# A change to a kernel

A Trainium2 kernel in Tile. Each change is traced through the code before it is run; then its result is given, and at the end why.

## The inputs

From the reference program:

~~~python
kernel_name = 'mk_conv_attn_hybrid_d2_conv_nhwc96_2d6478'
~~~

The reference program's inputs, by name, type and shape:

~~~text
x: float32 [32, 56, 56, 96]
L0_conv_Wr: float32 [96, 4]
L0_conv_br: float32 [4]
L0_conv_Wpw: float32 [4, 96, 384]
L0_conv_bpw: float32 [4, 384]
L0_conv_Wdw: float32 [4, 3, 3, 384]
L0_conv_bdw: float32 [4, 384]
L0_conv_Wpwl: float32 [4, 384, 96]
L0_conv_bpwl: float32 [4, 96]
L0_conv_g1: float32 [384]
L0_conv_b1: float32 [384]
L0_conv_m1: float32 [384]
L0_conv_v1: float32 [384]
L0_conv_g2: float32 [384]
L0_conv_b2: float32 [384]
L0_conv_m2: float32 [384]
L0_conv_v2: float32 [384]
L0_conv_g3: float32 [96]
L0_conv_b3: float32 [96]
L0_conv_m3: float32 [96]
L0_conv_v3: float32 [96]
L1_attn_w1: float32 [192, 96]
L1_attn_bn1_gamma: float32 [192]
L1_attn_bn1_beta: float32 [192]
L1_attn_bn1_mean: float32 [192]
L1_attn_bn1_var: float32 [192]
L1_attn_r: float32 [192, 192]
L1_attn_i: float32 [192, 192]
L1_attn_rb: float32 [192]
L1_attn_ib: float32 [192]
L1_attn_w2: float32 [96, 192]
L1_attn_bn2_gamma: float32 [96]
L1_attn_bn2_beta: float32 [96]
L1_attn_bn2_mean: float32 [96]
L1_attn_bn2_var: float32 [96]
L1_ffn_W1: float32 [384, 96]
L1_ffn_b1: float32 [384]
L1_ffn_W2: float32 [96, 384]
L1_ffn_b2: float32 [96]
~~~

## The kernel

This version passes the check below. Parts that the changes do not touch are left out, as marked.

~~~python
from contextlib import ExitStack
import numpy as np
import concourse.bass as bass
import concourse.tile as tile
from concourse import mybir
from concourse._compat import with_exitstack
from concourse.masks import make_identity
F32 = mybir.dt.float32
F16 = mybir.dt.float16
E5M2 = mybir.dt.float8e5
AF = mybir.ActivationFunctionType
ALU = mybir.AluOpType
AX = mybir.AxisListType
NE = 4
C = 96
M = 384
NC3 = M // 128
S = 56
N = S * S
CH = 192
K1 = S // 2 + 1
NQ = S // 2
PA = 4 * K1
SP64 = 64
KR = 2 * K1
PB = 2 * S
NS = 4
SW = S // NS
SQ = SW // 2
FWD = [(0, 8), (8, 8), (16, 8), (24, 4)]
T = SW * S
TH = T // 2
BW = 8
TB = BW * S
G = 4
WAVES = (
    (((0, 0), (0, 1), (0, 2), (0, 3)), ((1, 0), (1, 1), (1, 2), (1, 3))),
    (((0, 4), (0, 5), (0, 6), (1, 6)),),
)
ON_VECTOR = (((2, 0, 4),), ((2, 4, 3), (1, 4, 2)))
TURN = {at: q for p in WAVES for wave in p for q, at in enumerate(wave)}
NPE = 2
GK = 8
NX1 = 4
GROUPS = [(0, 16), (16, 13)]
NKIND = 3
NSTK = 9 * NC3 + 2 * NC3 + 1
NMIX = NSTK + NPE * (G - 1)
EPS_CONV = 1e-3
EPS_ATTN = 1e-5
EPS_LN = 1e-5
ROWS = {}
_at = 0
for _name, _n in [
    ("g1", M), ("v1", M), ("g3", C), ("v3", C), ("ag", CH), ("ab", CH), ("am", CH), ("av", CH),
    ("cg", C), ("cv", C), ("br", NE),
]:
    ROWS[_name] = (_at, _at + _n)
    _at += _n
NROWS = _at
VECS = {}
_at = 0
for _name, _n in [
    ("g1", 3), ("b1", 3), ("m1", 3), ("v1", 3), ("g2", 3), ("b2", 3), ("m2", 3), ("v2", 3),
    ("g3", 1), ("b3", 1), ("m3", 1), ("v3", 1), ("cg", 1), ("cb", 1), ("cm", 1), ("cv", 1),
    ("rd", 2), ("id", 2), ("rb", 2), ("ib", 2), ("fb1", 3), ("fb2", 1),
]:
    VECS[_name] = (_at, _at + _n)
    _at += _n
NVECS = _at
PE, DVE, ACT, POOL, SP = "PE", "DVE", "ACT", "POOL", "SP"
class Stream:
    def __init__(self, name, priority, gen, ready):
        self.name, self.priority, self.gen, self.ready = name, priority, gen, ready
        self.engine, self.after, self.takes = None, (), {}
    def wants(self, asked):
        if isinstance(asked, str):
            asked = (asked,)
        self.engine = asked[0]
        self.after = list(asked[1]) if len(asked) > 1 else []
        takes = asked[2] if len(asked) > 2 else ()
        if isinstance(takes, int):
            takes = ("ps",) * takes
        elif isinstance(takes, str):
            takes = (takes,)
        self.takes = {tag: takes.count(tag) for tag in takes}
class Plan:
    TAIL = {PE: 0.2, DVE: 0.12, ACT: 0.14, POOL: 0.1, SP: 0.0}
    SLACK = {PE: 0.05, DVE: 0.2, ACT: 0.1, POOL: 1.2, SP: 0.0}
    def __init__(self, **buffers):
        self.free = dict.fromkeys((PE, DVE, ACT, POOL, SP), 0.0)
        self.now = self.ready = 0.0
        self.events = {}
        self.streams = []
        self.buffers = {tag: [0.0] * n for tag, n in buffers.items()}
        self.busy = dict.fromkeys(self.free, 0.0)
        self.port = {DVE: (0.0, 0.0), POOL: (0.0, 0.0)}
        self.gap = (0.0, 0.0)
    def tick(self, engine, us, port=False):
        start = max(self.free[engine], self.ready)
        if port:
            lo, hi = self.port[POOL if engine == DVE else DVE]
            if lo <= start < hi:
                start = hi
            self.port[engine] = (start, start + us)
        self.free[engine] = start + us
        self.now = max(self.now, start + us + self.TAIL[engine])
        self.busy[engine] += us
    def done(self, *key, late=0.0):
        self.events[key] = self.now + late
    def release(self, tag="ps", at=None):
        self.buffers[tag].append(self.now if at is None else at)
        self.buffers[tag].sort()
    def release_after(self, n, used):
        used.append(self.now)
        if len(used) == n:
            self.release(at=max(used))
    def idle(self):
        (lo, hi), self.gap = self.gap, (0.0, 0.0)
        return hi - lo
    def spawn(self, name, priority, gen):
        stream = Stream(name, priority, gen, self.now)
        self.streams.append(stream)
        self._advance(stream)
    def _advance(self, stream):
        engine = stream.engine
        try:
            stream.wants(next(stream.gen))
        except StopIteration:
            self.streams.remove(stream)
        same = engine == stream.engine and engine != DVE
        stream.ready = self.free[engine] if same else self.now
    def run(self):
        while self.streams:
            best = None
            for stream in self.streams:
                if any(len(self.buffers[tag]) < n for tag, n in stream.takes.items()):
                    continue
                ready = stream.ready
                missing = False
                for key in stream.after:
                    at = self.events.get(key)
                    if at is None:
                        missing = True
                        break
                    ready = max(ready, at)
                if missing:
                    continue
                for tag, n in stream.takes.items():
                    ready = max(ready, self.buffers[tag][n - 1])
                at = max(ready, self.free[stream.engine] + self.SLACK[stream.engine])
                key = (at, stream.priority, ready)
                if best is None or key < best[0]:
                    best = key, ready, stream
            if best is None:
                raise RuntimeError(
                    "no stream can go on: "
                    + "; ".join(
                        f"{s.name} {[k for k in s.after if k not in self.events]} {s.takes}"
                        for s in self.streams
                    )
                )
            _, ready, stream = best
            has = self.free[PE]
            for tag, n in stream.takes.items():
                has = max(has, self.buffers[tag][n - 1])
                del self.buffers[tag][:n]
            self.gap = (has, ready) if stream.engine == PE else (0.0, 0.0)
            self.now = self.ready = ready
            self._advance(stream)
def _size(ap):
    return int(np.prod(ap.shape[1:]))
class Engine:
    def __init__(self, plan, engine, namespace, port=False):
        self.plan, self.engine, self.namespace, self.port = plan, engine, namespace, port
        self.loaded = []
    @property
    def behind(self):
        self.plan.ready = max(self.plan.ready, self.plan.now)
        return self
# ... lines 181 to 228 left out
):
    nc = tc.nc
    NB = x.shape[0]
    plan = None
    cp = ctx.enter_context(tc.tile_pool(name="const", bufs=1))
    psp = ctx.enter_context(tc.tile_pool(name="ps", bufs=4, space=bass.MemoryType.PSUM))
    dram = ctx.enter_context(tc.tile_pool(name="dram", bufs=2, space=bass.MemoryType.DRAM))
    def const(shape, dt, name):
        return cp.tile(shape, dt, tag=name, name=name)
    def psum(name):
        ps = psp.tile([128, 1024], F32, tag="ps", name=name)
        if plan is not None:
            for _ in range(min(40, int((plan.idle() - 0.3) / 0.19))):
                nc.tensor.matmul(ps[:PB, 0:PB], dftb_s, dftb_s, start=True, stop=True)
        return ps
    xpad = [const([C, (S + 2) * S], F32, f"x_{i}") for i in range(2)]
    xs = [xpad[b % 2][:, S : S + N] for b in range(NB)]
# ... lines 246 to 251 left out
    mixp = ctx.enter_context(tc.tile_pool(name="mix", bufs=2))
    prep = tc.tile_pool(name="prep", bufs=1)
    pp = prep.__enter__()
    row_s = pp.tile([128, NROWS], F32, tag="row_s", name="row_s")
# ... lines 256 to 272 left out
    f1 = pp.tile([C, M], F32, tag="f1", name="f1")
    nc.sync.dma_start(f1, fw1t)
    f2 = pp.tile([128, NC3, C], F32, tag="f2", name="f2")
    nc.sync.dma_start(f2, fw2t)
    w2_s = const([128, NKIND, 2, C], F32, "w2_s")
    nc.gpsimd.memset(w2_s, 0.0)
    nl_s = const([128, 4, NKIND], F32, "nl_s")
    lo = VECS["rd"][0]
    in_vecs = vecs[:, lo : lo + 8].rearrange("p (n h) -> p n h", h=2)
    for kind in range(NKIND):
        at = 128 * kind
# ... lines 284 to 299 left out
        at = SP64 * r + 8
# ... lines 301 to 303 left out
    ones = const([C, 128], F32, "ones")
# ... lines 305 to 307 left out
    def vec(name):
        lo, hi = VECS[name]
        return vec_s[:, lo:hi]
    def turned(q):
        return (slice(32 * q, 128), slice(0, 128 - 32 * q)), (slice(0, 32 * q), slice(128 - 32 * q, 128))
# ... lines 313 to 318 left out
    dc = const([128, 2, 2], F32, "dc")
    nrd = const([128, NKIND], F32, "nrd")
# ... lines 321 to 325 left out
    def row(name, p=128):
        lo, hi = ROWS[name]
        return row_s[:p, lo:hi]
    def bn_scale(to, gamma, var, eps):
        nc.vector.tensor_scalar_add(to, var, eps)
        nc.scalar.activation(to, to, AF.Sqrt)
        nc.vector.reciprocal(to, to)
        nc.vector.tensor_mul(to, to, gamma)
# ... lines 334 to 337 left out
    s1row = pp.tile([C, M], F32, tag="s1row", name="s1row")
    bn_scale(s1row, row("g1", C), row("v1", C), EPS_CONV)
    s3row = pp.tile([128, C], F32, tag="s3row", name="s3row")
    bn_scale(s3row, row("g3"), row("v3"), EPS_CONV)
    sarow = pp.tile([128, CH], F32, tag="sarow", name="sarow")
    bn_scale(sarow, row("ag"), row("av"), EPS_ATTN)
    scrow = pp.tile([128, C], F32, tag="scrow", name="scrow")
# ... lines 345 to 349 left out
    for kind in range(NKIND):
        for j in range(2):
            nc.vector.tensor_mul(w2_s[:, kind, j, :], w2_s[:, kind, j, :], scrow)
    mean_m = pp.tile([C, C], F32, tag="mean_m", name="mean_m")
    nc.gpsimd.memset(mean_m, 1.0 / C)
    center_m = pp.tile([C, C], F32, tag="center_m", name="center_m")
# ... lines 356 to 363 left out
    for h, (at, n) in enumerate(((0, 128), (128, CH - 128))):
# ... lines 365 to 383 left out
    def bn_shift(to, beta, mean, scale, tag):
        tmp = pp.tile(list(mean.shape), F32, tag=tag, name=tag)
        nc.vector.tensor_mul(tmp, mean, scale)
        nc.vector.tensor_sub(to, beta, tmp)
# ... lines 388 to 395 left out
        for to, at in turned(q):
# ... lines 397 to 400 left out
    dfta_all = pp.tile([128, NQ, PA], F32, tag="dfta_all", name="dfta_all")
# ... lines 402 to 406 left out
    for r in range(2):
        at = slice(SP64 * r, SP64 * r + SP64)
# ... lines 409 to 411 left out
        )
    dftc_s = const([PB, PB], F32, "dftc_s")
    nc.sync.dma_start(dftc_s, dftc)
    dftd_s = const([PA, NQ, PB], F32, "dftd_s")
    nc.sync.dma_start(dftd_s, dftd)
    nc.vector.tensor_copy(fw1, f1, saturate=False)
    nc.vector.tensor_copy(fw2, f2, saturate=False)
    q1 = pp.tile([128, NC3], E5M2, tag="q1", name="q1")
    nc.vector.tensor_copy(q1, vec("fb1"), saturate=False)
    nc.vector.tensor_copy(fb1, q1)
    q2 = pp.tile([128, 1], E5M2, tag="q2", name="q2")
    nc.vector.tensor_copy(q2, vec("fb2"), saturate=False)
    nc.vector.tensor_copy(fb2, q2)
    prep.__exit__(None, None, None)
    sp = ctx.enter_context(tc.tile_pool(name="strip", bufs=1))
    diag = [[const([128, 9, 32], F32, f"diag_{i}_{c}") for c in range(NPE)] for i in range(2)]
    hp = [const([128, G * BW + 2, S + 2], F32, f"hp_{c}") for c in range(NC3)]
    for t in hp:
        nc.gpsimd.memset(t, 0.0)
    g2 = const([PB, max(nk + nk % 2 for _, nk in GROUPS), CH], F32, "g2")
    nc.gpsimd.memset(g2, 0.0)
    h2 = [const([128, G * TB], F32, f"h2_{c}") for c in range(NC3)]
    def slots(ps, p, n, width, used):
        return ps[:p, 0 : n * width].rearrange("p (n w) -> p n w", w=width)[:, :, 0:used]
    def halves(ps, p, n=TH):
        return slots(ps, p, 2, 512, n)
    def as_halves(ap):
        return ap.rearrange("p (j t) -> p j t", j=2)
    plan = Plan(ps=4, mir=2, zo=1, h16=4, x1=NX1)
    V, W, A, P, Q = (
        Engine(plan, DVE, nc.vector), Engine(plan, DVE, nc.vector, True), Engine(plan, ACT, nc.scalar),
        Engine(plan, POOL, nc.gpsimd), Engine(plan, SP, nc.sync),
    )
    def mm(to, lhsT, rhs, start=True, stop=True, share=1):
        n, m = _size(to), _size(lhsT)
        if rhs.dtype == F32:
            us = 2 * max(0.00084 * n + 0.004, 0.00088 * m)
        else:
            us = 0.00042 * n + 0.004
        plan.tick(PE, us / share)
        nc.tensor.matmul(to, lhsT, rhs, start=start, stop=stop)
    def transpose(to, ap, eye):
        plan.tick(PE, 0.083)
        nc.tensor.transpose(to, ap, eye)
    def arrives(nbytes, *key):
        plan.done(*key, late=1.4 + nbytes / 220e3)
    mixed, small_of, wk2s, gds, yds, zs, x1s = {}, {}, {}, {}, {}, {}, {}
    def loads():
        for b in range(NB):
            yield SP, [(key, b - 2, s) for s in range(NS) for key in ("x read", "x1 by") if b >= 2]
            if b:
                Q.dma_start(xs[b], x[b])
            arrives(4 * C * N if b else 0, "x", b)
    def mixing():
        for b in range(NB):
            yield DVE, [("x", b)] + [("x1", b - 2, s) for s in range(NS) if b >= 2]
            pooled = mixp.tile([C, 1], F32, tag="pooled", name=f"pooled_{b}")
            V.tensor_reduce(pooled, xs[b], AX.X, ALU.add)
            pool_b = mixp.tile([C, 128], F32, tag="pool_b", name=f"pool_b_{b}")
            V.behind.tensor_scalar(pool_b, ones, pooled, 1.0 / N, ALU.mult, ALU.mult)
            rw = mixp.tile([128, NE + 1], F32, tag="rw", name=f"rw_{b}")
            yield POOL
            P.memset(rw[:, NE : NE + 1], 1.0)
            yield PE, (), 1
            ps = psum(f"ps_rw_{b}")
            mm(ps[:, 0:NE], pool_b, wr_s)
            yield DVE
            V.tensor_add(rw[:, 0:NE], ps[:, 0:NE], br_s)
            plan.release()
            yield ACT
            A.activation(rw[:, 0:NE], rw[:, 0:NE], AF.Sigmoid)
            yield DVE
            wk = mixp.tile([C, M], F32, tag="wk", name=f"wk_{b}")
            V.tensor_scalar_mul(wk, wpw_s[:, 0, :], rw[:C, 0:1])
            for e in range(1, NE):
                W.behind.scalar_tensor_tensor(wk, wpw_s[:, e, :], rw[:C, e : e + 1], wk, ALU.mult, ALU.add)
            yield DVE
            by = rw.rearrange("p (k e) -> p k e", k=1)
            prod = mixp.tile([128, NMIX, NE + 1], F32, tag="prod", name=f"prod_{b}", bufs=1)
            W.tensor_mul(prod, stk_s, by.to_broadcast([128, NMIX, NE + 1]))
            small = mixp.tile([128, NMIX], F32, tag="small", name=f"small_{b}")
            V.behind.tensor_reduce(small, prod, AX.X, ALU.add)
            mixed[b] = wk
            small_of[b] = small
            plan.done("wk", b)
            for c in range(NPE):
                plan.spawn("diagonals", 3, diagonals(b, c))
            yield DVE
            wk2 = mixp.tile([128, NC3, C], F32, tag="wk2", name=f"wk2_{b}")
            V.tensor_scalar_mul(wk2, wpwl_s[:, 0], rw[:, 0:1])
            for e in range(1, NE):
                W.behind.scalar_tensor_tensor(wk2, wpwl_s[:, e], rw[:, e : e + 1], wk2, ALU.mult, ALU.add)
            yield SP
            wk2s[b] = [wk2]
            for q in range(1, G):
                wk2q = mixp.tile([128, NPE, C], F32, tag=f"wk2_{q}", name=f"wk2_{b}_{q}")
                for to, at in turned(q):
                    Q.dma_start(wk2q[to], wk2[at, 0:NPE])
                wk2s[b].append(wk2q)
            arrives(4 * 3 * 128 * NPE * C, "wk2", b)
    def diagonals(b, c):
        yield POOL, [("dwt", b - 2, 1, 0)] * (b >= 2)
        taps = small_of[b][:, 9 * c : 9 * c + 9].rearrange("p (t k) -> p t k", k=1)
        P.tensor_mul(
            diag[b % 2][c],
            ident32.rearrange("p (k j) -> p k j", k=1).to_broadcast([128, 9, 32]),
            taps.to_broadcast([128, 9, 32]),
        )
        plan.done("diag", b, c)
    def parts_of_all():
        for b in range(NB):
            for p in range(2):
                yield b, p, ((b, 0) if p else (b - 1, 1)) if (b, p) != (0, 0) else None
    def readers(b, p, c):
        on_pe = [("dwt", b, p, i) for i, w in enumerate(WAVES[p]) if c in [at[0] for at in w]]
        return on_pe + [("dwv", b, p, c)] * (c in [at[0] for at in ON_VECTOR[p]])
    def expansion():
        for b, p, before in parts_of_all():
            xb = xpad[b % 2]
            for c in (2, 0, 1):
                for part, (at, ns) in enumerate((((0, (9, 9)), (18, (8, 8))), ((0, (8, 8)), (16, (9,))))[p]):
                    yield PE, [("wk", b)] + (readers(*before, c) if before else []), 1
                    wk = mixed[b]
                    ps = psum(f"ps_pw_{b}_{p}_{c}_{part}")
                    for j, n in enumerate(ns):
                        lo = (G * BW * p + at + j * n) * S
                        mm(
                            ps[:, 512 * j : 512 * j + n * S],
                            wk[:, 128 * c : 128 * c + 128],
                            xb[:, lo : lo + n * S],
                        )
                    plan.spawn("evac pw", 3, expanded(b, p, c, part, at, ns, ps))
            plan.done("exp", b, p)
# ... lines 545 to 558 left out
    def convolved_tensor():
        for b, p, before in parts_of_all():
            for i, wave in enumerate(WAVES[p]):
                needs = [("prj", *before)] if before else []
                for c in {c for c, _ in wave}:
                    needs += [("hp", b, p, c, 0), ("hp", b, p, c, 1), ("diag", b, c)]
                yield PE, needs, 2
                ps = [psum(f"ps_dw_{b}_{p}_{i}_{u}") for u in range(2)]
                for t in range(9):
                    w, h = divmod(t, 3)
                    for q, (c, k) in enumerate(wave):
                        for g in range(G):
                            at = slice(32 * g, 32 * g + 32)
                            to = 32 * ((g + q) % G)
                            bank = 512 * (q % 2)
                            lo = BW * (k % G) + w
                            mm(
                                ps[q // 2][to : to + 32, bank : bank + TB],
                                diag[b % 2][c][at, t, :],
                                hp[c][at, lo : lo + BW, h : h + S],
                                start=(t == 0),
                                stop=(t == 8),
                                share=12.7,
                            )
                plan.tick(PE, 0.4)
                plan.done("dwt", b, p, i)
                plan.spawn("evac dw", 6, convolved(b, p, i, wave, ps))
    def convolved(b, p, i, wave, ps):
        for q, (c, k) in enumerate(wave):
            yield ACT
            at = NSTK + NPE * (q - 1) + c if q else 10 * NC3 + c
            A.activation(
                h2[c][:, TB * (k % G) : TB * (k % G) + TB],
                ps[q // 2][:, 512 * (q % 2) : 512 * (q % 2) + TB],
                AF.Relu,
                bias=small_of[b][:, at : at + 1],
            )
            if q % 2:
                plan.release()
        plan.done("h2t", b, p, i)
    def convolved_vector():
        for b, p, before in parts_of_all():
            for c, k0, nk in ON_VECTOR[p]:
                at = k0 % G
                to = h2[c][:, TB * at : TB * (at + nk)]
                to3 = to.rearrange("p (w h) -> p w h", h=S)
                needs = [("hp", b, p, c, 0), ("hp", b, p, c, 1)]
                if before:
                    needs.append(("prj", *before))
                for t in range(9):
                    yield (ACT if t == 0 else DVE), needs
                    small = small_of[b]
                    w, h = divmod(t, 3)
                    seen = hp[c][:, BW * at + w : BW * (at + nk) + w, h : h + S]
                    weight = small[:, 9 * c + t : 9 * c + t + 1]
                    if t == 0:
                        A.activation(to3, seen, AF.Copy, scale=weight)
                    else:
                        W.scalar_tensor_tensor(to3, seen, weight, to3, ALU.mult, ALU.add)
                plan.done("dwv", b, p, c)
                yield ACT
                k = 10 * NC3 + c
                A.activation(to, to, AF.Relu, bias=small[:, k : k + 1])
                plan.done("h2v", b, p, c)
    def projection():
        for b, p, _ in parts_of_all():
            needs = [("h2t", b, p, i) for i in range(len(WAVES[p]))] + [("wk2", b)]
            needs += [("h2v", b, p, c) for c, *_ in ON_VECTOR[p]]
            for s, blocks in (((0, (0, 1)), (1, (2, 3))), ((2, (4, 5)), (3, (6,))))[p]:
                yield PE, needs + [("exp", b, 1)] * (s == 1), 1
                ps = psum(f"ps_pwl_{b}_{s}")
                for c in range(NC3):
                    for j, k in enumerate(blocks):
                        at = TB * (k % G)
                        mm(
                            ps[:C, 512 * j : 512 * j + TB],
                            wk2s[b][TURN.get((c, k), 0)][:, c, :],
                            h2[c][:, at : at + TB],
                            start=(c == 0),
                            stop=(c == NC3 - 1),
                        )
                plan.spawn("evac prj", 6, projected(b, s, blocks, ps))
            plan.done("prj", b, p)
    def projected(b, s, blocks, ps):
# ... lines 643 to 652 left out
        if b not in x1s:
            x1s[b] = dram.tile([C, N], F32, tag="x1", name=f"x1_{b}", bufs=3)
        at = slice(blocks[0] * TB, (blocks[-1] + 1) * TB)
        Q.dma_start(x1s[b][:, at], xs[b][:, at])
        arrives(4 * C * n * TB, "x1 by", b, s)
    def moments(name, xt, lo, n, who, out, kept=None):
        ps = psum(f"ps_t_{name}")
# ... lines 660 to 662 left out
        seen = slots(ps, PB, n, 128, C)
# ... lines 664 to 669 left out
        st = sp.tile([PB, 8, 6], F32, tag=f"st_{who}", name=f"st_{name}")[:, 0:n]
        for q in range(n):
            V.bn_stats(st[:, q, :], seen[:, q, :])
        dm = sp.tile([PB, 2, 8], F32, tag=f"dm_{who}", name=f"dm_{name}")[:, :, 0:n]
# ... lines 674 to 685 left out
        rstd = sp.tile([np_, 8], F32, tag=f"rstd_{who}", name=f"rstd_{name}")[:, 0:n]
        A.activation(rstd, v, AF.Sqrt, bias=eps_ln[:np_], scale=1.0 / C)
# ... lines 688 to 692 left out
    def forward(parity):
        for b in range(NB):
            for s in range(parity, NS, 2):
                yield PE, [("x1", b, s)] + [("g2 read", b - 2)] * (b >= 2), 1
                if b not in gds:
                    gds[b] = dram.tile([2, SP64, NQ, CH], F32, tag="gd", name=f"gd_{b}")
# ... lines 699 to 702 left out
                for q0 in range(0, n, 4):
# ... lines 704 to 717 left out
                    ha = sp.tile([128, 4, CH], F32, tag=f"ha{parity}", name=f"ha_{b}_{s}_{q0}")
# ... lines 719 to 730 left out
                    for q in range(0, 4, 2):
                        for odd in range(2):
                            for r in range(2):
# ... lines 734 to 736 left out
                                mm(
                                    ps[SP64 * c : SP64 * c + SP64, to : to + CH],
                                    dfta_s[at, lo + q0 + q + odd, :],
                                    ha[at, q + odd, :],
# ... lines 741 to 743 left out
                    g = sp.tile([128, 4, CH], F32, tag=f"g{parity}", name=f"g_{b}_{s}_{q0}")
                    A.copy(
                        g.rearrange("p (j o) m -> p o j m", o=2),
                        ps.rearrange("p (o j w) -> p o j w", o=2, j=2)[:, :, :, 0:CH],
                    )
                    plan.release()
                    yield SP
                    at = lo + q0
                    for c in range(2):
                        Q.dma_start(gd[c, :, at : at + 4, :], g[SP64 * c : SP64 * c + SP64])
                arrives(8 * SP64 * 4 * CH, "g", b, s)
    def frequency_loads():
        n = 0
        for b in range(NB):
            for i, (k0, nk) in enumerate(GROUPS):
                yield SP, [("g", b, s) for s in range(NS)] + [("g2", n - 1)] * (n >= 1)
                for c in range(2):
                    Q.dma_start(
                        g2[S * c : S * c + S, 0:nk, :],
                        gds[b][c, 2 * k0 : 2 * (k0 + nk)].rearrange("(k i) q m -> (i q) k m", i=2),
                    )
                arrives(4 * PB * nk * CH, "g2 here", n)
                n += 1
            plan.done("g2 read", b)
    def frequencies():
        n = 0
        flat = g2.rearrange("p k m -> p (k m)")
        for b in range(NB):
            for i, (k0, nk) in enumerate(GROUPS):
                for kind in range(NKIND):
                    yield PE, [("g2 here", n)] + [("z read", n - 1)] * (n >= 1), 1
                    ps = psum(f"ps_b_{b}_{k0}_{kind}")
                    size = (nk + (kind < 2)) // 2
                    for j in range(size):
                        at = 2 * CH * j + 128 * kind
                        mm(ps[:, 128 * j : 128 * j + PB], flat[:, at : at + 128], dftb_s)
                    plan.spawn("nonlinearity", 4, nonlinearity(n, b, k0, size, kind, ps))
                plan.done("g2", n)
                plan.spawn("spectrum", 4, spectrum(n, b, i, k0, nk))
                n += 1
    def nonlinearity(n, b, k0, nk, kind, ps):
        rd, idg, rb, ib = (nl_s[:, j, kind : kind + 1] for j in range(4))
        nr = nrd[:, kind : kind + 1]
        re = slots(ps, 128, nk, 128, S)
        im = ps[:, 0 : nk * 128].rearrange("p (n w) -> p n w", w=128)[:, :, S:PB]
        yield ACT
        zt = sp.tile([128, GK, PB], F32, tag=f"z_{kind}", name=f"z_{b}_{k0}_{kind}")
        zs[n, kind] = zt
        zr, zi = zt[:, 0:nk, 0:S], zt[:, 0:nk, S:PB]
        A.activation(zi, re, AF.Identity, scale=idg, bias=ib)
        first = k0 == 0 and kind < 2
        if first:
            A.activation(zr, re, AF.Identity, scale=rd, bias=rb)
            yield DVE
            n0 = CH - 128 if kind else 128
            at0 = zt[:n0, 0, 0 : S + 1 : S]
            V.tensor_add(at0, at0, dc[:n0, kind, :])
        yield ACT, (), "mir"
        used = []
        m = sp.tile([128, GK, PB], F32, tag="mir", name=f"mir_{b}_{k0}_{kind}", bufs=2)
        mr, mi = m[:, 0:nk, 0:S], m[:, 0:nk, S:PB]
        plan.spawn("imaginary parts", 0, imaginary_parts(n, kind, im, zi, mi, rd, nr, used))
        if not first:
            A.activation(zr, re, AF.Identity, scale=rd, bias=rb)
        A.activation(mr, im, AF.Abs, scale=idg)
        plan.release_after(2, used)
        yield POOL
        P.tensor_add(mr, mr, zr)
        yield ACT, [("im", n, kind)]
        A.activation(m[:, 0:nk, :], m[:, 0:nk, :], AF.Relu)
        yield DVE
        W.scalar_tensor_tensor(zr, zr, 2.0, mr, ALU.mult, ALU.max)
        W.scalar_tensor_tensor(zi, zi, 0.0, mi, ALU.max, ALU.subtract)
        plan.release("mir")
        plan.done("z", n, kind)
    def imaginary_parts(n, kind, im, zi, mi, rd, nr, used):
        yield DVE
        V.scalar_tensor_tensor(mi, im, nr, zi, ALU.mult, ALU.add)
        V.behind.scalar_tensor_tensor(zi, im, rd, zi, ALU.mult, ALU.add)
        plan.release_after(2, used)
        plan.done("im", n, kind)
    def spectrum(n, b, i, k0, nk):
        for at in range(0, nk, GK):
            some = min(GK, nk - at)
            needs = [("z", n, kind) for kind in range(NKIND)] + [("y", n - 1)] * (n >= 1)
            yield PE, needs + [("yt read", b - 2, s) for s in range(NS) if b >= 2], 1
            if b not in yds:
                yds[b] = dram.tile([PA, NQ, C], F32, tag="yd", name=f"yd_{b}")
            ps = psum(f"ps_w2_{b}_{k0}_{at}")
            for k in range(0, some, 2):
                w, j = min(2, some - k), (at + k) // 2
                to = slots(ps, PB, GK, 128, C)[:, k : k + w, :]
                used = 128 if w == 2 else CH - 128
                mm(to, zs[n, 1][:used, j, :], w2_s[:used, 1, 0:w, :], stop=False)
                for u in range(w):
                    mm(to[:, u, :], zs[n, 2 * u][:, j, :], w2_s[:, 2 * u, u, :], start=False, stop=u == w - 1)
            if at + some == nk:
                plan.done("z read", n)
            yield ACT, (), "zo"
            zo = sp.tile([PB, GK, C], F32, tag="zo", name=f"zo_{b}_{k0}_{at}")
            A.copy(zo[:, 0:some, :], slots(ps, PB, some, 128, C))
            plan.release()
            yield PE, (), 1
            ps = psum(f"ps_c_{b}_{k0}_{at}")
            for a in range(0, some, 4):
                e = min(a + 4, some)
                mm(
                    ps[:PB, 128 * a : 128 * e].rearrange("p (n w) -> p n w", w=128)[:, :, 0:C],
                    dftc_s,
                    zo[:, a:e, :],
                )
            yield DVE
            V.tensor_copy(zo[:, 0:some, :], slots(ps, PB, some, 128, C))
            plan.release()
            if at + some == nk:
                plan.done("y", n)
            yield SP
            k = k0 + at
            Q.dma_start(
                yds[b][4 * k : 4 * (k + some)].rearrange("(k a) q m -> (a q) k m", a=4), zo[:, 0:some, :]
            )
            plan.release("zo", plan.now + 2.6)
        arrives(4 * PB * GK * C, "yd", b, i)
    def inverse(parity):
        for b in range(NB):
            for s in range(parity, NS, 2):
                yield SP, [("yd", b, i) for i in range(len(GROUPS))] + [("x1 by", b, s) for s in range(NS)], "x1"
                strip = sp.tile([C, T], F32, tag="x1", name=f"x1_{b}_{s}", bufs=NX1)
                Q.dma_start(strip, x1s[b][:, s * T : s * T + T])
                yt = sp.tile([PA, SQ, C], F32, tag=f"yt{parity}", name=f"yt_{b}_{s}")
                q0 = s * SQ
                Q.dma_start(yt[0:PB], yds[b][0:PB, q0 : q0 + SQ, :])
                Q.dma_start(yt[PB:PA], yds[b][PB:PA, q0 : q0 + SQ, :])
                arrives(4 * PA * SQ * C + 4 * C * T, "yt", b, s)
                plan.done("yt read", b, s)
                yield PE, [("yt", b, s)], 1
                ps = psum(f"ps_d_{b}_{s}")
                for q in range(SQ):
                    mm(ps[:C, 128 * q : 128 * q + PB], yt[:, q, :], dftd_s[:, s * SQ + q, :])
                yield DVE
                strip3 = strip.rearrange("p (q t) -> p q t", t=PB)
                V.scalar_tensor_tensor(
                    strip3, slots(ps, C, SQ, 128, PB), cb[:C], strip3, ALU.add, ALU.add
                )
                plan.release()
# ... lines 889 to 893 left out
                nm = sp.tile([PB, SQ], F32, tag=f"nm{parity}", name=f"nm_{b}_{s}")
# ... lines 895 to 897 left out
                nt8 = sp.tile([PB, SQ, C], E5M2, tag=f"nt8{parity}", name=f"nt8_{b}_{s}")
                for q in range(SQ):
# ... lines 900 to 902 left out
                    )
                yield PE, (), 1
                ps = psum(f"ps_n_{b}_{s}")
                for q in range(SQ):
                    mm(ps[:C, 128 * q : 128 * q + PB], nt8[:, q, :], ident8)
                yield ACT
                n = sp.tile([C, T], E5M2, tag=f"n8{parity}", name=f"n8_{b}_{s}")
                A.activation(
                    n.rearrange("p (q t) -> p q t", t=PB), slots(ps, C, SQ, 128, PB), AF.Copy,
                    saturate=False,
                )
                plan.release()
                h8 = {}
                for c in range(NC3):
                    yield PE, (), 1
                    ps = psum(f"ps_f1_{b}_{s}_{c}")
                    for j in range(2):
                        mm(
                            ps[:, 512 * j : 512 * j + TH],
                            fw1[:, 128 * c : 128 * c + 128],
                            n[:, j * TH : j * TH + TH],
                        )
                    plan.spawn("hidden", 2, hidden(parity, b, s, c, ps, h8))
                yield PE, [("h8", b, s, c) for c in range(NC3)], 1
                ps = psum(f"ps_f2_{b}_{s}")
                for c in range(NC3):
                    for j in range(2):
                        mm(
                            ps[:C, 512 * j : 512 * j + TH],
                            fw2[:, c, :],
                            h8[c][:, j * TH : j * TH + TH],
                            start=(c == 0),
                            stop=(c == NC3 - 1),
                        )
                yield ACT, (), "h16"
                y16 = sp.tile([128, T], F16, tag="h16", name=f"y16_{b}_{s}", bufs=4)[:C]
                A.copy(as_halves(y16), halves(ps, C))
                plan.release()
                yield DVE
                V.tensor_scalar(y16, y16, fb2[:C], None, ALU.add)
                yield POOL
                P.tensor_add(strip, strip, y16)
                plan.release("h16")
                yield SP
                Q.dma_start(out[b, :, s * T : s * T + T], strip)
                plan.release("x1", plan.now + 3.0)
    def hidden(parity, b, s, c, ps, h8):
        yield ACT, (), "h16"
        h16 = sp.tile([128, T], F16, tag="h16", name=f"h16_{b}_{s}_{c}", bufs=4)
        A.copy(as_halves(h16), halves(ps, 128))
        plan.release()
        yield DVE
        V.tensor_scalar(h16, h16, fb1[:, c : c + 1], 0.0, ALU.add, ALU.max)
        yield POOL
        h = sp.tile([128, T], E5M2, tag=f"h8{parity}_{c}", name=f"h8_{b}_{s}_{c}")
        P.tensor_copy(h, h16, saturate=False)
        plan.release("h16")
        h8[c] = h
        plan.done("h8", b, s, c)
    with tc.manual_schedule():
        for name, priority, stream in (
            ("loads", 8, loads()), ("mixing", 6, mixing()), ("inverse", 1, inverse(0)),
            ("inverse", 0, inverse(1)), ("frequency loads", 0, frequency_loads()),
            ("frequencies", 1, frequencies()), ("forward", 0, forward(0)),
            ("forward", 0, forward(1)), ("projection", 7, projection()),
            ("vector", 5, convolved_vector()), ("tensor", 2, convolved_tensor()),
            ("expansion", 7, expansion()),
        ):
            plan.spawn(name, priority, stream)
        plan.run()
def _dft_constants():
    i = np.arange(S)
    k1 = np.arange(K1)
    a = np.zeros((2, S, NQ, K1, 2, 2))
    d = np.zeros((K1, 2, 2, NQ, 2, S))
    weight = np.where((k1 == 0) | (k1 == S // 2), 0.5, 1.0)
    for w in range(S):
# ... lines 980 to 985 left out
    angle = 2 * np.pi * np.outer(i, i) / S
    cos = np.cos(angle).reshape(NQ, 2, S)
    sin = np.sin(angle).reshape(NQ, 2, S)
    bm = np.zeros((2, 2, NQ, 2, S))
    cm = np.zeros((2, S, 2, 2, NQ))
    for p in range(2):
# ... lines 992 to 1003 left out
def _lay_out(i):
    def chunks(v):
        v = np.asarray(v)
        return np.moveaxis(v.reshape((NC3, 128) + v.shape[1:]), 0, 1)
    def padded(v):
        o = np.zeros((128, 1), np.float32)
        o[:C, 0] = v
        return o
    def two(v):
        o = np.zeros((128, 2), np.float32)
        o[:C] = np.asarray(v).reshape(2, C).T
        return o
    i = {k: np.asarray(v) for k, v in i.items()}
    L, A, F = "L0_conv_", "L1_attn_", "L1_ffn_"
# ... lines 1018 to 1053 left out
def kernel(**inputs):
# ... lines 1055 to 1059 left out
    args = [
        nc.dram_tensor(k, v.shape, mybir.dt.from_np(v.dtype), kind="ExternalInput").ap()
        for k, v in arrays.items()
    ]
    args.append(nc.dram_tensor("out_0_dram", (nb, C, N), F32, kind="ExternalOutput").ap())
# ... lines 1065 to 1070 left out
~~~

## The check

Each version is built for the chip and then run in the instruction-level simulator with its race detector on. The run must end, and the outputs must be finite and agree with the reference within bounds. A version can fail by a data race, a semaphore race, a deadlock, NaN or inf, wrong values, a read of memory that it has not written, or a refusal by the build. The simulator fills memory that was never written with NaN and refuses most reads of bytes that still belong to an earlier tile. Tile gives a tile its slot at its first write; tiles of one tag take their slots in the order in which the code first writes them, while other ready work may be reordered; a deadlock over slots is found when the kernel is built.

## Change 1, to the kernel above

~~~diff
--- before.py
+++ after.py
@@ -40,9 +40,10 @@
 ON_VECTOR = (((2, 0, 4),), ((2, 4, 3), (1, 4, 2)))
 TURN = {at: q for p in WAVES for wave in p for q, at in enumerate(wave)}
 NPE = 2
-GK = 8
+GK = 10
+KB = 5
 NX1 = 4
-GROUPS = [(0, 16), (16, 13)]
+GROUPS = [(0, 10), (10, 10), (20, 9)]
 NKIND = 3
 NSTK = 9 * NC3 + 2 * NC3 + 1
 NMIX = NSTK + NPE * (G - 1)
@@ -86,7 +87,7 @@
         self.takes = {tag: takes.count(tag) for tag in takes}
 class Plan:
     TAIL = {PE: 0.2, DVE: 0.12, ACT: 0.14, POOL: 0.1, SP: 0.0}
-    SLACK = {PE: 0.05, DVE: 0.2, ACT: 0.1, POOL: 1.2, SP: 0.0}
+    SLACK = {PE: 0.0, DVE: 0.0, ACT: 0.0, POOL: 0.0, SP: 0.0}
     def __init__(self, **buffers):
         self.free = dict.fromkeys((PE, DVE, ACT, POOL, SP), 0.0)
         self.now = self.ready = 0.0
@@ -111,10 +112,10 @@
     def release(self, tag="ps", at=None):
         self.buffers[tag].append(self.now if at is None else at)
         self.buffers[tag].sort()
-    def release_after(self, n, used):
+    def release_after(self, n, used, tag="ps"):
         used.append(self.now)
         if len(used) == n:
-            self.release(at=max(used))
+            self.release(tag, max(used))
     def idle(self):
         (lo, hi), self.gap = self.gap, (0.0, 0.0)
         return hi - lo
@@ -428,8 +429,9 @@
     hp = [const([128, G * BW + 2, S + 2], F32, f"hp_{c}") for c in range(NC3)]
     for t in hp:
         nc.gpsimd.memset(t, 0.0)
-    g2 = const([PB, max(nk + nk % 2 for _, nk in GROUPS), CH], F32, "g2")
-    nc.gpsimd.memset(g2, 0.0)
+    g2s = [const([PB, GK, CH], F32, f"g2_{i}") for i in range(2)]
+    for t in g2s:
+        nc.gpsimd.memset(t, 0.0)
     h2 = [const([128, G * TB], F32, f"h2_{c}") for c in range(NC3)]
     def slots(ps, p, n, width, used):
         return ps[:p, 0 : n * width].rearrange("p (n w) -> p n w", w=width)[:, :, 0:used]
@@ -437,7 +439,7 @@
         return slots(ps, p, 2, 512, n)
     def as_halves(ap):
         return ap.rearrange("p (j t) -> p j t", j=2)
-    plan = Plan(ps=4, mir=2, zo=1, h16=4, x1=NX1)
+    plan = Plan(ps=4, nl=2, zo=1, h16=4, x1=NX1)
     V, W, A, P, Q = (
         Engine(plan, DVE, nc.vector), Engine(plan, DVE, nc.vector, True), Engine(plan, ACT, nc.scalar),
         Engine(plan, POOL, nc.gpsimd), Engine(plan, SP, nc.sync),
@@ -464,11 +466,12 @@
             arrives(4 * C * N if b else 0, "x", b)
     def mixing():
         for b in range(NB):
-            yield DVE, [("x", b)] + [("x1", b - 2, s) for s in range(NS) if b >= 2]
+            yield ACT, [("x", b)] + [("x1", b - 2, s) for s in range(NS) if b >= 2]
             pooled = mixp.tile([C, 1], F32, tag="pooled", name=f"pooled_{b}")
-            V.tensor_reduce(pooled, xs[b], AX.X, ALU.add)
-            pool_b = mixp.tile([C, 128], F32, tag="pool_b", name=f"pool_b_{b}")
-            V.behind.tensor_scalar(pool_b, ones, pooled, 1.0 / N, ALU.mult, ALU.mult)
+            A.activation(xs[b], xs[b], AF.Copy, accum_out=pooled)
+            yield DVE
+            pool_b = mixp.tile([C, 128], F32, tag="pool_b", name=f"pool_b_{b}", bufs=1)
+            V.tensor_scalar(pool_b, ones, pooled, 1.0 / N, ALU.mult, ALU.mult)
             rw = mixp.tile([128, NE + 1], F32, tag="rw", name=f"rw_{b}")
             yield POOL
             P.memset(rw[:, NE : NE + 1], 1.0)
@@ -495,7 +498,7 @@
             small_of[b] = small
             plan.done("wk", b)
             for c in range(NPE):
-                plan.spawn("diagonals", 3, diagonals(b, c))
+                plan.spawn("diagonals", 5, diagonals(b, c))
             yield DVE
             wk2 = mixp.tile([128, NC3, C], F32, tag="wk2", name=f"wk2_{b}")
             V.tensor_scalar_mul(wk2, wpwl_s[:, 0], rw[:, 0:1])
@@ -582,7 +585,7 @@
                             )
                 plan.tick(PE, 0.4)
                 plan.done("dwt", b, p, i)
-                plan.spawn("evac dw", 6, convolved(b, p, i, wave, ps))
+                plan.spawn("evac dw", 0, convolved(b, p, i, wave, ps))
     def convolved(b, p, i, wave, ps):
         for q, (c, k) in enumerate(wave):
             yield ACT
@@ -756,113 +759,135 @@
         n = 0
         for b in range(NB):
             for i, (k0, nk) in enumerate(GROUPS):
-                yield SP, [("g", b, s) for s in range(NS)] + [("g2", n - 1)] * (n >= 1)
+                yield SP, [("g", b, s) for s in range(NS)] + [("g2", n - 2)] * (n >= 2)
                 for c in range(2):
                     Q.dma_start(
-                        g2[S * c : S * c + S, 0:nk, :],
+                        g2s[n % 2][S * c : S * c + S, 0:nk, :],
                         gds[b][c, 2 * k0 : 2 * (k0 + nk)].rearrange("(k i) q m -> (i q) k m", i=2),
                     )
-                arrives(4 * PB * nk * CH, "g2 here", n)
+                arrives(5 * PB * nk * CH, "g2 here", n)
                 n += 1
             plan.done("g2 read", b)
     def frequencies():
         n = 0
-        flat = g2.rearrange("p k m -> p (k m)")
         for b in range(NB):
             for i, (k0, nk) in enumerate(GROUPS):
+                flat = g2s[n % 2].rearrange("p k m -> p (k m)")
                 for kind in range(NKIND):
-                    yield PE, [("g2 here", n)] + [("z read", n - 1)] * (n >= 1), 1
+                    yield PE, [("g2 here", n)] + [("z read", n - 1)] * (n >= 1 and kind == 2), 1
                     ps = psum(f"ps_b_{b}_{k0}_{kind}")
                     size = (nk + (kind < 2)) // 2
                     for j in range(size):
                         at = 2 * CH * j + 128 * kind
                         mm(ps[:, 128 * j : 128 * j + PB], flat[:, at : at + 128], dftb_s)
-                    plan.spawn("nonlinearity", 4, nonlinearity(n, b, k0, size, kind, ps))
+                    plan.spawn("nonlinearity", 3, nonlinearity(n, b, k0, size, kind, ps))
                 plan.done("g2", n)
                 plan.spawn("spectrum", 4, spectrum(n, b, i, k0, nk))
                 n += 1
     def nonlinearity(n, b, k0, nk, kind, ps):
         rd, idg, rb, ib = (nl_s[:, j, kind : kind + 1] for j in range(4))
-        nr = nrd[:, kind : kind + 1]
         re = slots(ps, 128, nk, 128, S)
         im = ps[:, 0 : nk * 128].rearrange("p (n w) -> p n w", w=128)[:, :, S:PB]
-        yield ACT
-        zt = sp.tile([128, GK, PB], F32, tag=f"z_{kind}", name=f"z_{b}_{k0}_{kind}")
-        zs[n, kind] = zt
-        zr, zi = zt[:, 0:nk, 0:S], zt[:, 0:nk, S:PB]
-        A.activation(zi, re, AF.Identity, scale=idg, bias=ib)
-        first = k0 == 0 and kind < 2
-        if first:
-            A.activation(zr, re, AF.Identity, scale=rd, bias=rb)
+        yield ACT, (), "nl"
+        u, w, mr, mi = (
+            sp.tile([128, GK // 2, S], F32, tag=f"nl{j}", name=f"nl{j}_{b}_{k0}_{kind}", bufs=2)[:, 0:nk]
+            for j in range(4)
+        )
+        used, over = [], []
+        A.activation(w, re, AF.Identity, scale=idg, bias=ib)
+        imaginary = imaginary_parts(n, b, k0, nk, kind, im, w, mi, used, over)
+        if k0 == 0 and kind < 2:
+            A.activation(u, re, AF.Identity, scale=rd, bias=rb)
             yield DVE
             n0 = CH - 128 if kind else 128
-            at0 = zt[:n0, 0, 0 : S + 1 : S]
-            V.tensor_add(at0, at0, dc[:n0, kind, :])
-        yield ACT, (), "mir"
-        used = []
-        m = sp.tile([128, GK, PB], F32, tag="mir", name=f"mir_{b}_{k0}_{kind}", bufs=2)
-        mr, mi = m[:, 0:nk, 0:S], m[:, 0:nk, S:PB]
-        plan.spawn("imaginary parts", 0, imaginary_parts(n, kind, im, zi, mi, rd, nr, used))
-        if not first:
-            A.activation(zr, re, AF.Identity, scale=rd, bias=rb)
+            V.tensor_add(u[:n0, 0, 0:1], u[:n0, 0, 0:1], dc[:n0, kind, 0:1])
+            V.tensor_add(w[:n0, 0, 0:1], w[:n0, 0, 0:1], dc[:n0, kind, 1:2])
+            yield ACT
+            plan.spawn("imaginary parts", 0, imaginary)
+        else:
+            plan.spawn("imaginary parts", 0, imaginary)
+            A.activation(u, re, AF.Identity, scale=rd, bias=rb)
         A.activation(mr, im, AF.Abs, scale=idg)
         plan.release_after(2, used)
         yield POOL
-        P.tensor_add(mr, mr, zr)
-        yield ACT, [("im", n, kind)]
-        A.activation(m[:, 0:nk, :], m[:, 0:nk, :], AF.Relu)
+        P.tensor_add(mr, mr, u)
+        yield ACT
+        A.activation(mr, mr, AF.Relu)
+        yield DVE, [("z read", n - 1)] * (n >= 1)
+        zr = spectrum_of(n, b, k0, kind)[:, 0:nk, 0:S]
+        W.scalar_tensor_tensor(zr, u, 2.0, mr, ALU.mult, ALU.max)
+        plan.release_after(2, over, "nl")
+        plan.done("z", n, kind, 0)
+    def imaginary_parts(n, b, k0, nk, kind, im, w, mi, used, over):
         yield DVE
-        W.scalar_tensor_tensor(zr, zr, 2.0, mr, ALU.mult, ALU.max)
-        W.scalar_tensor_tensor(zi, zi, 0.0, mi, ALU.max, ALU.subtract)
-        plan.release("mir")
-        plan.done("z", n, kind)
-    def imaginary_parts(n, kind, im, zi, mi, rd, nr, used):
+        V.scalar_tensor_tensor(mi, im, nrd[:, kind : kind + 1], w, ALU.mult, ALU.add)
+        V.behind.scalar_tensor_tensor(w, im, nl_s[:, 0, kind : kind + 1], w, ALU.mult, ALU.add)
+        plan.release_after(2, used)
+        yield ACT
+        A.activation(mi, mi, AF.Relu)
+        yield DVE, [("z read", n - 1)] * (n >= 1)
+        zi = spectrum_of(n, b, k0, kind)[:, 0:nk, S:PB]
+        W.scalar_tensor_tensor(zi, w, 0.0, mi, ALU.max, ALU.subtract)
+        plan.release_after(2, over, "nl")
+        plan.done("z", n, kind, 1)
+    def spectrum_of(n, b, k0, kind):
+        if (n, kind) not in zs:
+            zs[n, kind] = sp.tile([128, GK // 2, PB], F32, tag=f"z_{kind}", name=f"z_{b}_{k0}_{kind}")
+        return zs[n, kind]
+    def spectrum(n, b, i, k0, nk):
+        needs = [("z", n, kind, j) for kind in range(NKIND) for j in range(2)]
+        needs += [("y", n - 1)] * (n >= 1)
+        yield PE, needs + [("yt read", b - 2, s) for s in range(NS) if b >= 2], 1
+        if b not in yds:
+            yds[b] = dram.tile([PA, NQ, C], F32, tag="yd", name=f"yd_{b}")
+        ps = psum(f"ps_w2_{b}_{k0}")
+        def place(k, w=1):
+            at = 512 * (k // KB) + C * (k % KB)
+            return ps[:PB, at : at + C * w]
+        for k in range(0, nk, 2):
+            w, j = min(2, nk - k), k // 2
+            mixed_z = zs[n, 1][:, j, :]
+            if w == 2 and k % KB < KB - 1:
+                mm(place(k, 2), mixed_z, w2_s[:, 1].rearrange("p u c -> p (u c)"), stop=False)
+                for u in range(2):
+                    mm(place(k + u), zs[n, 2 * u][:, j, :], w2_s[:, 2 * u, u, :], start=False, stop=u == 1)
+            else:
+                for u in range(w):
+                    mm(place(k + u), mixed_z, w2_s[:, 1, u, :], stop=False)
+                    mm(place(k + u), zs[n, 2 * u][:, j, :], w2_s[:, 2 * u, u, :], start=False)
+        plan.done("z read", n)
+        def banks(ap):
+            full = nk // KB
+            yield (
+                ap[:, 0 : full * KB, :].rearrange("p (j k) c -> p j (k c)", j=full),
+                slots(ps, PB, full, 512, KB * C),
+            )
+            if nk % KB:
+                n = C * (nk % KB)
+                yield ap[:, full * KB : nk, :].rearrange("p k c -> p (k c)"), ps[:PB, 512 * full : 512 * full + n]
+        yield ACT, (), "zo"
+        zo = sp.tile([PB, GK, C], F32, tag="zo", name=f"zo_{b}_{k0}")
+        for to, seen in banks(zo):
+            A.copy(to, seen)
+        plan.release()
+        yield PE, (), 1
+        ps = psum(f"ps_c_{b}_{k0}")
+        for at in range(0, nk, KB):
+            e = min(at + KB, nk)
+            mm(
+                ps[:PB, 512 * (at // KB) : 512 * (at // KB) + C * (e - at)], dftc_s,
+                zo[:, at:e, :].rearrange("p k c -> p (k c)"),
+            )
         yield DVE
-        V.scalar_tensor_tensor(mi, im, nr, zi, ALU.mult, ALU.add)
-        V.behind.scalar_tensor_tensor(zi, im, rd, zi, ALU.mult, ALU.add)
-        plan.release_after(2, used)
-        plan.done("im", n, kind)
-    def spectrum(n, b, i, k0, nk):
-        for at in range(0, nk, GK):
-            some = min(GK, nk - at)
-            needs = [("z", n, kind) for kind in range(NKIND)] + [("y", n - 1)] * (n >= 1)
-            yield PE, needs + [("yt read", b - 2, s) for s in range(NS) if b >= 2], 1
-            if b not in yds:
-                yds[b] = dram.tile([PA, NQ, C], F32, tag="yd", name=f"yd_{b}")
-            ps = psum(f"ps_w2_{b}_{k0}_{at}")
-            for k in range(0, some, 2):
-                w, j = min(2, some - k), (at + k) // 2
-                to = slots(ps, PB, GK, 128, C)[:, k : k + w, :]
-                used = 128 if w == 2 else CH - 128
-                mm(to, zs[n, 1][:used, j, :], w2_s[:used, 1, 0:w, :], stop=False)
-                for u in range(w):
-                    mm(to[:, u, :], zs[n, 2 * u][:, j, :], w2_s[:, 2 * u, u, :], start=False, stop=u == w - 1)
-            if at + some == nk:
-                plan.done("z read", n)
-            yield ACT, (), "zo"
-            zo = sp.tile([PB, GK, C], F32, tag="zo", name=f"zo_{b}_{k0}_{at}")
-            A.copy(zo[:, 0:some, :], slots(ps, PB, some, 128, C))
-            plan.release()
-            yield PE, (), 1
-            ps = psum(f"ps_c_{b}_{k0}_{at}")
-            for a in range(0, some, 4):
-                e = min(a + 4, some)
-                mm(
-                    ps[:PB, 128 * a : 128 * e].rearrange("p (n w) -> p n w", w=128)[:, :, 0:C],
-                    dftc_s,
-                    zo[:, a:e, :],
-                )
-            yield DVE
-            V.tensor_copy(zo[:, 0:some, :], slots(ps, PB, some, 128, C))
-            plan.release()
-            if at + some == nk:
-                plan.done("y", n)
-            yield SP
-            k = k0 + at
-            Q.dma_start(
-                yds[b][4 * k : 4 * (k + some)].rearrange("(k a) q m -> (a q) k m", a=4), zo[:, 0:some, :]
-            )
-            plan.release("zo", plan.now + 2.6)
+        for to, seen in banks(zo):
+            V.tensor_copy(to, seen)
+        plan.release()
+        plan.done("y", n)
+        yield SP
+        Q.dma_start(
+            yds[b][4 * k0 : 4 * (k0 + nk)].rearrange("(k a) q m -> (a q) k m", a=4), zo[:, 0:nk, :]
+        )
+        plan.release("zo", plan.now + 2.6)
         arrives(4 * PB * GK * C, "yd", b, i)
     def inverse(parity):
         for b in range(NB):
@@ -922,7 +947,7 @@
                             fw1[:, 128 * c : 128 * c + 128],
                             n[:, j * TH : j * TH + TH],
                         )
-                    plan.spawn("hidden", 2, hidden(parity, b, s, c, ps, h8))
+                    plan.spawn("hidden", 1, hidden(parity, b, s, c, ps, h8))
                 yield PE, [("h8", b, s, c) for c in range(NC3)], 1
                 ps = psum(f"ps_f2_{b}_{s}")
                 for c in range(NC3):
@@ -961,12 +986,12 @@
         plan.done("h8", b, s, c)
     with tc.manual_schedule():
         for name, priority, stream in (
-            ("loads", 8, loads()), ("mixing", 6, mixing()), ("inverse", 1, inverse(0)),
-            ("inverse", 0, inverse(1)), ("frequency loads", 0, frequency_loads()),
-            ("frequencies", 1, frequencies()), ("forward", 0, forward(0)),
-            ("forward", 0, forward(1)), ("projection", 7, projection()),
-            ("vector", 5, convolved_vector()), ("tensor", 2, convolved_tensor()),
-            ("expansion", 7, expansion()),
+            ("loads", 6, loads()), ("mixing", 5, mixing()), ("inverse", 3, inverse(0)),
+            ("inverse", 0, inverse(1)), ("frequency loads", 1, frequency_loads()),
+            ("frequencies", 0, frequencies()), ("forward", 0, forward(0)),
+            ("forward", 2, forward(1)), ("projection", 7, projection()),
+            ("vector", 6, convolved_vector()), ("tensor", 5, convolved_tensor()),
+            ("expansion", 5, expansion()),
         ):
             plan.spawn(name, priority, stream)
         plan.run()
~~~

### Trace

1. Hunks in order.
- `GK` 8→10, new `KB = 5`, `GROUPS` becomes (0,10), (10,10), (20,9).
- `SLACK` zeroed: alters the order in which `Plan` emits instructions.
- `release_after` takes a tag.
- `g2` [112,16,192] becomes two tiles `g2s` [112,10,192], both memset to 0.
- Plan buffer `mir=2` becomes `nl=2`.
- `mixing`: the sum comes from an in-place ACT Copy of `xs[b]` with `accum_out=pooled`; `pool_b` gets `bufs=1`.
- Priorities of "diagonals" and "evac dw".
- `frequency_loads` writes `g2s[n % 2]` after `("g2", n - 2)`; `frequencies` gates only kind 2 on `("z read", n - 1)`.
- `nonlinearity`/`imaginary_parts`: tags `nl0..nl3` [128,5,56], `z_{kind}` [128,5,112] through `spectrum_of`.
- `spectrum`: five results of 96 columns per PSUM bank, `zo` [112,10,96].
- Priorities of "hidden" and the top-level streams.

2. In-place Copy. `A.activation(xs[b], xs[b], AF.Copy, accum_out=pooled)` waits on `("x", b)`, so it is emitted after the load. `expansion` reads `xpad` only after `("wk", b)`, later in the same `mixing` trip. Values of `xs[b]` are unchanged. The Trainium skill, "ScalarE activation tables: per-element evaluation and per-set limits", states that the accumulator output adds the fp32 results along the free dimension and works whichever table is read: that is the old sum over 3136 elements. `pooled` is written only there and read by `V.tensor_scalar` after `yield DVE`; Tile orders that pair. `__getattr__` and `issue` are partly left out.

3. `pool_b` with one slot. Tile b+1 is written after `mm(ps[:, 0:NE], pool_b, wr_s)` of trip b in the same generator, so the slot's last reader precedes it.

4. Is a `g2s` tile overwritten before it is read? n=0 → tile 0, n=1 → 1, n=2 → 0 after `("g2", 0)`, which `frequencies` marks after all three kinds' matmuls. n=3 (next batch) → tile 1 after `("g2", 1)`. Source rows end at 2·29 = 58 ≤ 64. The wait on n−2 matches the two tiles.

5. Reads of `flat` (1920 columns). nk=10: size is 11//2 = 5 for kinds 0 and 1, and 5 for kind 2; the last read is 384·4+256 = 1792..1920. nk=9: sizes 5, 5, 4. Kind 1, j=4 reads 1664..1792, whose upper 64 columns lie in slot 9, which this load does not write. They hold group n−2's data, or the memset zeros: written and finite. PSUM use ends at 128·4+112 = 624, and size 5 equals `GK // 2`.

6. Arithmetic of the nonlinearity. `u` replaces the early `zr`, `w` the early `zi`. The old `0 : S + 1 : S` slice added `dc[..., 0]` to the real element and `dc[..., 1]` to the imaginary one; the two new adds do the same on `u` and `w`, and are emitted before `plan.spawn("imaginary parts", ...)`. `mi` is computed from `w` before `w` is updated. Relu covers `mr` and `mi` separately, and the final operations equal the old ones with `zr`, `zi` as outputs. All operands start at partition 0; POOL touches only `mr` and `u` in SBUF.

7. `z_{kind}` has one slot. Both writers wait on `("z read", n - 1)` before `spectrum_of` creates the tile, and that event follows all of spectrum n−1's matmuls into `ps_w2`. `spectrum` waits for both halves, `("z", n, kind, j)` with j = 0, 1.

8. Can kinds 0 and 1 of group n take both `nl` slots while kind 2 of n−1 lacks one? All three have priority 3 and the same engine; `ready` at spawn is the end of their PE work, which only grows, and ties go to the earlier stream. Kind 2 of n−1 is therefore served first, and its gate `("z read", n - 2)` was met before its matmuls. Kinds 0 and 1 of n release `ps` before they block on "z read", and kind 2 of n takes no `ps` until then, so spectrum n−1 finds a PSUM tile. `nl` is released after both final writes, leaving at most two live tiles per tag against `bufs=2`.

9. Accumulation in `ps_w2`. The Trainium skill, "PSUM — Partial Sum Buffer", states that a first matmul clears the written-bits of its whole bank on the 32-partition quadrants it writes, but not the data, and warns against two open groups that both start in the same bank and quadrant.
- k=0: start on columns 0..192, then adds on 0..96 and 96..192.
- k=2: start on 192..384; results 0 and 1 are complete, only their bits are cleared.
- k=4: 4 % 5 = 4, split branch: 384..480 start then add; `place(5)` = 512..608 start then add.
- k=6: 608..800. k=8, nk=10: 800..992.
No output crosses column 512, and each start follows the previous group's last add; the same page says matmuls complete in program order.

10. nk=9, k=8, w=1 now contracts all 128 rows of `zs[n, 1][:, 4, :]`, where the old code took 64. Rows 64..127 come from the stale slot 9 of step 5, finite. Do they leak in? In the paired case those rows belong to frequency k+1 and meet the same `w2_s[64:, 1, 0, :]` when result k is formed, so a correct result k requires those weights to be zero; `memset(w2_s, 0.0)` supplies the zeros. The fill lines are left out. Finite times zero adds nothing. `zs[n, 2]` is not read at j=4.

11. `banks`. nk=10: full=2, two runs of 480 columns, all written. nk=9: 0..480, then 512..896, matching `place(5..8)`. `ps` is rebound before the `dftc_s` matmuls, which write 0..480 and 512..992 (or 896); the closure reads the new binding on its second call. The inner `n` is local to `banks`. The store covers rows 0..40, 40..80, 80..116 = `PA`, and `inverse` waits on all three `("yd", b, i)`.

12. Space per partition: `g2` +3072, `z` −4032, `nl` against `mir` +1792, `zo` +768, `pool_b` −512: net +1088 bytes. The total cannot be formed from the printed lines.

13. New emission order. These printed reuses are held by events, not priorities: `diag` by "dwt", `hp` by `readers`, `h2` by "prj". The waits of `projected`, `forward`, `moments` and `expanded` are partly left out.

14. Weighing. No printed line yields a certain fault. What remains possible: a space refusal from the added kilobyte, then a slot deadlock from the new order. The riskiest new access is the 128-row read at k=8 of the nine-frequency group, closed by the memsets of `g2s` and `w2_s`. The version is expected to pass.

Verdict before the run: it passes the check (chance of passing: 74 in 100).

### Result

The version passed the check.

## Why change 1 passed

A near version failed with a data race:

~~~text
PsumBankConflict: PSUM bank conflict (core 0): PE WRITE(ps_w2_0_20_2301) and the earlier PE WRITE(ps_w2_0_20_2301) both use PSUM bank 3, partitions 0-31, and nothing orders them: the earlier instruction is PE instruction #1354 and engine PE is only synchronized with PE instructions through #1201. PSUM collision: two Tensor Engine matmuls from different row tiles (stationary operands at SBUF partitions 64 and 0, tiling mode 64x128) write the same PSUM bank quadrant (partitions 0-111 and 0-111) without ordering. The PE array runs different row tiles of one tiling mode concurrently; on trn2 this is NRT error 1004 (PSUM_COLLISION) at 4 or more fp32 columns per matmul and silently wrong sums at 1 [cut]
~~~

From that version to this one:

~~~diff
--- before.py
+++ after.py
@@ -845,5 +845,4 @@
             at = 512 * (k // KB) + C * (k % KB)
             return ps[:PB, at : at + C * w]
-        low = CH - 128
         for k in range(0, nk, 2):
             w, j = min(2, nk - k), k // 2
@@ -855,6 +854,5 @@
             else:
                 for u in range(w):
-                    at = slice(low * u, low * u + low)
-                    mm(place(k + u), mixed_z[at], w2_s[at, 1, u, :], stop=False)
+                    mm(place(k + u), mixed_z, w2_s[:, 1, u, :], stop=False)
                     mm(place(k + u), zs[n, 2 * u][:, j, :], w2_s[:, 2 * u, u, :], start=False)
         plan.done("z read", n)
~~~

The fragile place is the split branch of `spectrum`. Its line `mm(place(k + u), mixed_z, w2_s[:, 1, u, :], stop=False)` takes all 128 rows, so every `w2_s` matmul that `spectrum` issues into `ps_w2` contracts all 128 rows.

The near version sliced it with `slice(low * u, low * u + low)`, `low` = 64. The message names `ps_w2_0_20`, the nine-frequency group, and stationary operands at partitions 64 and 0. The likely pair is k=4, u=1 (rows 64..128 into `place(5)`, columns 512..608) and k=8, u=0 (rows 0..64 into `place(8)`, columns 800..896). Both lie in the tile's second bank. With nk=10, k=8 takes the paired branch, so each bank sees one 64-row tile only.

The rule comes from the message and from the Trainium skill, "PSUM — Partial Sum Buffer": different row tiles of one tiling mode may not write one bank quadrant without synchronization. That page also says matmuls complete in program order; the message does not accept this as ordering across row tiles. Whether the four matmuls between the pair would separate them on a chip is not run.

The old kernel's `[:used]` slice always started at partition 0, a single row tile.

The full-height form needs finite extra rows and zero blocks in `w2_s`. Slot 9 holds group n−2's load; the fill of `w2_s` is left out.

The trace in hindsight. Steps 9 and 10 decided it, but only in part: they checked written-bits and stale rows and never raised the row-tile rule that the 128-row operand satisfies. Step 9 leaned on program order, which the message rejects across row tiles.

Step 14, "closed by the memsets of `g2s`", is false for `g2s`: the nine-frequency groups n=2, 5, … follow ten-frequency loads n=0, 3, … into the same tile, so slot 9 always holds loaded data.

Step 10 inferred the zero blocks with the fill left out; steps 2 and 13 rested partly on left-out lines. The result settles, for the build and simulator, the +1088 bytes, the slot order and the `accum_out` sum.

To carry over. When a change repacks matmul outputs into shared PSUM banks, list each matmul's stationary start partition and row count per bank, tail group included. Two partial-height matmuls from different row tiles of one tiling mode must not write one bank quadrant with only queue order between them.
